# A change to a kernel

A Trainium2 kernel in raw Bass. Each change is traced through the code before it is run; then its result is given, and at the end why.

## The inputs

The reference program's inputs, by name, type and shape:

~~~text
x: float32 [4, 512, 128]
ctx_1024: float32 [4, 154, 128]
mask_1x1xSxS2_if1: int32 [1, 1, 512, 154]
L0_attn_Win: float32 [128, 256]
L0_attn_bin_: float32 [256]
L0_attn_Bp: float32 [256, 16]
L0_attn_Cp: float32 [16, 256]
L0_attn_Dp: float32 [256]
L0_attn_Wout: float32 [256, 128]
L0_attn_bout: float32 [128]
L0_xattn_Wq: float32 [128, 128]
L0_xattn_bq: float32 [128]
L0_xattn_Wk: float32 [128, 128]
L0_xattn_bk: float32 [128]
L0_xattn_Wv: float32 [128, 128]
L0_xattn_bv: float32 [128]
L0_xattn_Wo: float32 [128, 128]
L0_xattn_bo: float32 [128]
L0_ffn_router_w: float32 [8, 128]
L0_ffn_router_b: float32 [8]
L0_ffn_temperature: float32 [1]
L0_ffn_wg: float32 [8, 128, 256]
L0_ffn_wp: float32 [8, 128, 256]
L0_ffn_wo: float32 [8, 256, 128]
~~~

## The kernel

This version passes the check below. Parts that the changes do not touch are left out, as marked.

~~~python
from contextlib import ExitStack
import concourse.bass as bass
from concourse import mybir
P = 128
F32 = mybir.dt.float32
F32R = mybir.dt.float32r
BF16 = mybir.dt.bfloat16
I32 = mybir.dt.int32
ALU = mybir.AluOpType
ACT = mybir.ActivationFunctionType
AX = mybir.AxisListType
LN_EPS = 1e-5
DECAY = 0.9
ROUTE_EPS = 1e-8
TEMP_MIN = 0.1
SIGMOID_MAX = float(2 ** 60)
SINKHORN_ITERS = 3
MASKED = -float(2 ** 100)
def build_decoder(nc, x, ctx_seq, mask, Win, bin_, Bp, Cp, Dp, Wout, bout, Wq, bq, Wk, bk, Wv, bv,
                  Wo, bo, router_w, router_b, temperature, wg, wp, wo, out):
    NB, S, D = x.shape
    KEYS = ctx_seq.shape[1]
    INNER, STATE = Bp.shape
    E, _, FF = wg.shape
    H = 16
    DK = D // H
    T = S // P
    HI = INNER // P
    HF = FF // P
    K0 = P
    K1 = KEYS - K0
    Q = 32
    G = H // 4
    KPAD = K0 + Q
    PARTS = 3
    STACK = PARTS * PARTS * DK
    MROW = STACK
    DEEP = MROW + PARTS
    VC = Q
    QSCALE = float(DK) ** -0.5
    NBUF = 8
    LNS = ("mix", "att", "ffn")
    GB = 2
    GROUPS = NB // GB
    assert D == P and S == T * P and K1 <= Q and H * DK == D
    with ExitStack() as ctx:
        def sb(name, shape, dt=F32):
            return ctx.enter_context(nc.sbuf_tensor(name, shape, dt))
        def sem(name):
            return ctx.enter_context(nc.semaphore(name))
        def bank(name):
            return ctx.enter_context(nc.psum_tensor(name, [P, 512], F32))
        ident = sb("ident", [P, P])
        decay = sb("decay", [P, S])
        ident_bf = sb("ident_bf", [P, P], BF16)
# ... lines 56 to 80 left out
        mbiasT = sb("mbiasT", [P, S], BF16)
        mbiasT_rem = sb("mbiasT_rem", [P, S], BF16)
# ... lines 83 to 98 left out
        k_stack = [sb("k_stack%d" % i, [DEEP, H, KPAD], BF16) for i in range(2)]
        sig = sb("sig", [P, HI, S])
        xi_f = sb("xi_f", [P, HI, S])
        xi = [sb("xi_hi", [P, HI, S], F32R), sb("xi_lo", [P, HI, S], F32R)]
        mixT = sb("mixT", [P, S])
        x1 = sb("x1", [P, T, D])
        q_f = sb("q_f", [P, S])
        q_parts = sb("q_parts", [P, PARTS, S], BF16)
        nmax_mask = sb("nmax_mask", [P, T * KEYS])
        nmax = nmax_mask[:, 0:T * H].rearrange("p (t h) -> p t h", t=T)
        m_r = sb("m_r", [P, T, H])
        m_parts = sb("m_parts", [P, T, PARTS, H], BF16)
        mT = sb("mT", [PARTS * H, S], BF16)
        prob = sb("prob", [P, NBUF, S])
        wgp_raw = prob[:, 0:2 * E * FF // S, :].rearrange("p u n -> p (u n)").rearrange(
            "p (w e f) -> p w e f", w=2, e=E)
        wo_raw = ctx_in[:, :, :, :].rearrange("p b i d -> p (b i d)").rearrange("p (n m) -> p n m", n=2)
        ctxg = sb("ctxg", [P, 2, S])
        rz = sb("rz", [P, G, T, 4])
        cn = sb("cn", [P, T, D])
        x2 = sb("x2", [P, T, D])
        route = {n: sb("route_" + n, [P, GROUPS, T, GB, E]) for n in
                 ("diff", "exp", "log", "gate", "norm", "over", "tie", "rank", "pick", "w")}
        logit = route["pick"]
        rcol = {n: sb("rcol_" + n, [P, GROUPS, T, GB]) for n in ("max", "sum", "lse", "inv", "left", "kept", "kinv", "top")}
        top8 = sb("top8", [P, GROUPS, T, GB, 8])
        ecol_max = sb("ecol_max", [GB * E, 1])
# ... lines 126 to 132 left out
        q_stack = [sb("q_stack%d" % i, [P, H, S], BF16) for i in range(2)]
# ... lines 134 to 140 left out
        N = E * HF
        UNITS = NB * N
        NHID = 3
# ... lines 144 to 154 left out
        KCOL, VCOL, RCOL = slice(0, KEYS), slice(2 * P, 3 * P), slice(3 * P, 4 * P)
# ... lines 156 to 161 left out
        k_scr = [nc.dram_tensor("k_scr%d" % b, [PARTS, DK, H, KPAD], BF16, kind="Internal").ap() for b in range(NB)]
        w_scr = nc.dram_tensor("w_scr", [NB * E, S], F32, kind="Internal").ap()
        q_scr = [nc.dram_tensor("q_scr%d" % b, [PARTS, DK, H, S], BF16, kind="Internal").ap() for b in range(NB)]
# ... lines 165 to 204 left out
        def q_bank(b):
            return pA if b > 0 else pS2
        def score_bank(b, k):
            return pS[((NSA + NSB) * b + k) % len(pS)]
        def tokens_view(ps):
            return ps[:, 0:T * GB * E].rearrange("p (t b e) -> p t b e", t=T, b=GB)
        def f32(ap):
            return ap.bitcast(F32)
        def three_pass(eng, out_ap, lhs_hi, lhs_lo, rhs_hi, rhs_lo, start=True, stop=True):
            eng.matmul(out_ap, lhs_hi, rhs_hi, start=start, stop=False, skip_group_check=True)
            eng.matmul(out_ap, lhs_hi, rhs_lo, start=False, stop=False, skip_group_check=True)
            return eng.matmul(out_ap, lhs_lo, rhs_hi, start=False, stop=stop, skip_group_check=True)
        HEADS = [[0, 1, 2], [3, 4, 5], [6, 7, 8], [9, 10, 11], [12, 13], [14, 15]]
        SA_UNITS = [(qt, hs) for hs in HEADS for qt in range(T)]
        CHUNKS = [(0, 6), (6, 12), (12, 16)]
        NSA = len(SA_UNITS)
        SB_UNITS = [(g, j) for g in range(G) for j in (None, 0, 1, 2, 3)]
        NSB = len(SB_UNITS)
        LAG = 2
        WO_STEP = 2
        WO_STEPS = E // WO_STEP
        WO_COLS = WO_STEP * HF * D
        N_SMALL = 5
        EXPERT_STEP = 2
        EXPERT_STEPS = 2 * E // EXPERT_STEP
        EXPERTS_AT = [17, 18, 19, 20, 21, 22, 23, 24]
        BUSY_FROM = 6
        SECOND_AT = [0, 1, 2, 4, 5, 5, 5, 6]
        FIRST_QUERIES_AT = [6, 9, 9, 10, 11, 12, 13, 14, 15, 16, 16, 16]
        FIRST_KV_AT = [18, 18, 20, 25, 26, 26, 26, 27]
        FIRST_MIX_AT = [7, 7, 11, 13, 13, 14, 16, 16, 16, 17, 17, 18, 18, 19, 20, 20, 20, 21, 21,
                        25, 26, 28, 31, 32, 32, 33, 33]
        LAST_AT = [3, 3, 6, 6]
        QUERIES_AT = [0, 4, 4, 4, 7, 7, 8, 9, 10, 11, 11, 11]
        KV_AT = [15, 15, 17, 25, 26, 26, 26, 27]
        MIX_AT = [0, 0, 5, 9, 9, 9, 13, 13, 13, 13, 14, 14, 15, 15, 16, 15, 15, 16, 16,
                  19, 22, 24, 26, 27, 27, 28, 28]
        POST_AT = [12, 12, 14, 25, 26, 26, 26, 29, 33, 33, 33, 30]
        GROUP_AT = [6, 6, 9, 9]
        WO_AT = ([0, 0, 6, 9], [5, 8, 11, 14])
        OUT_T_AFTER = 2
        LEFT_AT = [0, 1, 1, 2, 2, 3, 4, 5, 5, 5, 7, 8, 8, 9, 8,
                   10, 11, 11, 11, 12, 12, 13, 14, 14, 15, 15, 15, 16, 16, 17, 18, 18, 18, 19, 19, 20, 21, 22, 23]
        ROUTER_AT = ([34, 35, 35, 36, 37, 38, 39, 40, 41, 42, 42, 43, 44, 45],
                     [0, 2, 3, 4, 6, 7, 8, 10, 12, 15])
        TM_PER = 7 + 2 + (SINKHORN_ITERS - 1) * 5
        ROUTE_STEPS = 12
        def mix_in(b):
            return [("norm_stats", b, "mix"), ("norm_scale", b, "mix"), ("norm", b, "mix"), ("norm_T", b, "mix"),
                    ("hi", b, "mix"), ("lo", b, "mix"), ("win", b, 0), ("exp_neg", b, 0), ("exp_neg", b, 1),
                    ("one_plus", b, 0), ("one_plus", b, 1), ("sigmoid", b, 0), ("sigmoid", b, 1), ("xi", b, 0),
                    ("xi", b, 1), ("xi_hi", b, 0), ("xi_lo", b, 0), ("xi_hi", b, 1), ("xi_lo", b, 1)]
        def mix_out(b):
            return [("mix_product", b, 0), ("mix_product", b, 1), ("scan", b, 0), ("mix_T", b, 0), ("x1", b, 0),
                    ("norm_stats", b, "att"), ("norm_scale", b, "att"), ("x1_bias", b, 0)]
        def queries(b):
            return [("norm", b, "att"), ("norm_T", b, "att"), ("hi", b, "att"), ("lo", b, "att"),
                    ("q_product", b, 0)] + [("q_split", b, n) for n in range(5)] + [
                ("q_park", b, 0), ("q_fetch", b, 0)]
        def keys_values(b):
            return [("ctx_T", b, 0), ("ctx_hi", b, 0), ("ctx_lo", b, 0), ("kv_product", b, 0), ("k_split", b, 0),
                    ("k_park", b, 0), ("k_fetch", b, 0), ("values", b, 0)]
        def last_group(b):
            return [("weigh", b, G - 1), ("copy_group", b, G - 1), ("by_token", b, G - 1), ("attn_norm", b, G - 1)]
        def router(grp):
            steps = [(name, grp, 0) for name in (
                "logits", "add_bias", "expert_max", "expert_exp", "expert_sum", "expert_ln", "expert_log", "col_max_T", "col_max",
                "col_max_back", "col_shift", "col_exp", "col_sum", "col_norm")]
            for it in range(1, SINKHORN_ITERS):
                steps += [("row_norm", grp, it), ("col_sum", grp, it), ("col_norm", grp, it)]
            return steps + [("gates", grp, 0), ("gates", grp, 1), ("gates", grp, 2), ("gates_T", grp, 0)]
        def post(b):
            return [("attn_T", b, 0), ("attn_hi", b, 0), ("attn_lo", b, 0), ("out_product", b, 0), ("x2", b, 0),
                    ("norm_stats", b, "ffn"), ("norm_scale", b, "ffn"), ("norm", b, "ffn"), ("norm_T", b, "ffn"),
                    ("hi", b, "ffn"), ("lo", b, "ffn"), ("residual", b, 0)]
        m0, o0, q0, kv0, m1 = mix_in(0), mix_out(0), queries(0), keys_values(0), mix_in(1)
        WIN, XI = m0.index(("win", 0, 0)), m0.index(("xi", 0, 0))
        STEPS = (m0[:1] + [("setup_win", 0, 0)] + m0[1:2] + [("ones", 0, 0)] + m0[2:3]
                 + [("setup_mix", 0, 0), ("mix_weights", 0, 0)] + m0[3:WIN] + [("mix_weights", 0, 1)] + m0[WIN:]
                 + [("setup_proj", 0, 0)] + kv0[:3] + o0[:2] + [("setup_mask", 0, 0)] + m1[:1] + o0[2:6] + kv0[3:5]
                 + o0[6:] + q0[:4] + kv0[5:] + q0[4:] + [("mask_T", 0, 0)] + m1[1:] + [("load_experts", 0, 0)])
        for b in range(NB):
            slots = [[] for _ in range(NSA + NSB + 3)]
            for u in range(NSA):
                slots[u].append(("scores_max", b, u))
            slots[NSA] += [("max_split", b, 0)]
            slots[NSA + 1] += [("max_T", b, 0)]
            slots[NSA + 2] += [("max_rows", b, 0)]
            B0 = NSA + 3
            slots[NSA] += [("keep_busy", b, 6)]
            for u in range(NSB):
                slots[B0 + u].append(("scores", b, u))
            def place(steps, at_slots):
                for step, slot in zip(steps, at_slots, strict=True):
                    slots[slot].append(step)
            if b == 0:
                place(mix_out(1), SECOND_AT)
            if b > 0:
                place(last_group(b - 1), LAST_AT)
            if b == 0:
                place([("split_experts", 0, n) for n in range(EXPERT_STEPS)], EXPERTS_AT)
            if b + 1 < NB:
# ... lines 307 to 309 left out
            if b + 1 < NB:
                place(keys_values(b + 1), FIRST_KV_AT if b == 0 else KV_AT)
            if b + 2 < NB:
                place(mix_in(b + 2) + mix_out(b + 2), FIRST_MIX_AT if b == 0 else MIX_AT)
            if b == NB - 2:
                place(router(0)[:len(ROUTER_AT[0])], ROUTER_AT[0])
            elif b == NB - 1:
                place([("load_wo", 0, i) for i in range(WO_STEPS)], WO_AT[0])
                place([("split_wo", 0, i) for i in range(WO_STEPS)], WO_AT[1])
                place(router(0)[len(ROUTER_AT[0]):], ROUTER_AT[1])
            for g in range(G - 1):
                place([("weigh", b, g), ("copy_group", b, g), ("by_token", b, g), ("attn_norm", b, g)],
                      [B0 + 5 * g + n for n in GROUP_AT])
            slots[B0 - 1] += [("keep_busy", b, 10)]
            STEPS += [step for slot in slots for step in slot]
        rest = last_group(NB - 1)[1:] + post(NB - 1) + router(1)
        left = [[step for step, at in zip(rest, LEFT_AT, strict=True) if at == u] for u in range(UNITS + LAG)]
        STEPS += last_group(NB - 1)[:1]
        for u in range(UNITS + LAG):
            if u < UNITS:
                STEPS.append(("expert_up", *divmod(u, N)))
            if u >= LAG:
                STEPS.append(("expert_down", *divmod(u - LAG, N)))
                if (u - LAG) % N == N - 1:
                    STEPS.append(("out_copy", (u - LAG) // N, 0))
            if u >= LAG + OUT_T_AFTER and (u - LAG - OUT_T_AFTER) % N == N - 1:
                STEPS.append(("out_T", (u - LAG - OUT_T_AFTER) // N, 0))
            STEPS += left[u]
# ... lines 338 to 340 left out
        def _(sp):
            sp.dma_start(res[:, 0, :, :], x[0].rearrange("(t p) d -> p t d", p=P)).then_inc(s_x[0], 16)
            sp.dma_start(win_raw, Win).then_inc(s_wwin, 16)
            sp.dma_start(bin_sb[:, :], bin_.rearrange("(h p) -> p h", p=P),
                         allow_slow_non_contiguous=True).then_inc(s_wwin, 16)
            sp.dma_start(cp_sb[:, :], Cp).then_inc(s_wmix, 16)
            sp.dma_start(bp_sb[:, :, :], Bp.rearrange("(h p) n -> p h n", p=P)).then_inc(s_wmix, 16)
            sp.dma_start(dp_sb[:, :], Dp.rearrange("(h p) -> p h", p=P),
                         allow_slow_non_contiguous=True).then_inc(s_wmix, 16)
            sp.dma_start(wout_raw, Wout.rearrange("(h p) d -> p h d", p=P)).then_inc(s_wmix, 16)
            sp.dma_start(rw_raw[:, :], router_w).then_inc(s_wmix, 16)
# ... lines 352 to 354 left out
            sp.dma_start(bv_row[:, :], bv.partition_broadcast(P)).then_inc(s_wproj, 16)
            sp.dma_start(ctx_in[:, :, 0, :], ctx_seq[:, 0:K0, :].rearrange("b k d -> k b d")).then_inc(s_ctx, 16)
            sp.dma_start(ctx_in[0:K1, :, 1, :], ctx_seq[:, K0:KEYS, :].rearrange("b k d -> k b d")).then_inc(s_ctx, 16)
            sp.dma_start(bout_sb[:, :], bout.rearrange("(p o) -> p o", o=1)).then_inc(s_wsmall, 16)
            sp.dma_start(bq_sb[:, :], bq.rearrange("(p o) -> p o", o=1)).then_inc(s_wsmall, 16)
# ... lines 360 to 363 left out
            sp.dma_start(res[:, 1, :, :], x[1].rearrange("(t p) d -> p t d", p=P)).then_inc(s_x[1], 16)
            def fetch_gate(b, e):
                sp.dma_start(w_wide[e], w_scr[E * b + e:E * b + e + 1, :].rearrange("o n -> (o n)").partition_broadcast(P)
                             ).then_inc(s_wide[e], 16)
            for step, b, n in STEPS:
# ... lines 369 to 381 left out
                                 wo[n * WO_STEP:(n + 1) * WO_STEP].rearrange("e (h p) d -> p e h d", p=P)
                                 ).then_inc(s_wo[n % 2], 16)
                elif step == "gates_T":
                    sp.wait_ge(s_wrow, b + 1)
                    sp.dma_start(w_scr[GB * E * b:GB * E * (b + 1), :], w_rows).then_inc(s_wscr, 16)
                    if b == 0:
                        sp.wait_ge(s_wscr, 16)
                        sp.wait_ge(s_x1b, NB)
                        sp.wait_ge(s_xn["att"], T * NB)
                        sp.wait_ge(s_scan, NB)
                        sp.wait_ge(s_tT["att"], NB)
                        sp.wait_ge(s_qscr, 16 * PARTS * NB)
                        for e in range(E):
                            if e == 4:
                                sp.wait_ge(s_pv, G * NB)
                            fetch_gate(0, e)
                    else:
                        sp.wait_ge(s_wscr, 32)
                        for e in range(E):
                            sp.wait_ge(s_gated, N * GB * b - N + HF * (e + 1))
                            fetch_gate(GB * b, e)
                elif step == "k_park":
                    sp.wait_ge(s_ksplit, 5 * b + 5)
                    sp.wait_ge(s_kones, 10)
                    for a in range(PARTS):
                        sp.dma_start(k_scr[b][a].rearrange("d h n -> h d n"), k_parts[:, a, :]).then_inc(s_kscr, 16)
                elif step == "k_fetch":
                    if b > 0:
                        sp.wait_ge(s_kst, 16 * PARTS * PARTS * b)
                    sp.wait_ge(s_kscr, 16 * PARTS * (b + 1))
                    if b >= 2:
                        sp.wait_ge(s_sb, NSB * (b - 1))
                    for a in range(PARTS):
                        for p_ in range(PARTS):
                            r0 = (a * PARTS + p_) * DK
                            sp.dma_start(k_stack[b % 2][r0:r0 + DK, :, :], k_scr[b][a]).then_inc(s_kst, 16)
                elif step == "q_park":
                    sp.wait_ge(s_qsplit, 5 * b + 5)
                    for p_ in range(PARTS):
                        sp.dma_start(q_scr[b][p_].rearrange("d h n -> h d n"), q_parts[:, p_, :]).then_inc(s_qscr, 16)
                elif step == "q_fetch":
                    if b > 1:
                        sp.wait_ge(s_qst, 16 * PARTS * (b - 1))
                    sp.wait_ge(s_qscr, 16 * PARTS * (b + 1))
                    if b >= 2:
                        sp.wait_ge(s_sb, NSB * (b - 1))
                    pieces = [(0, H)] if b > 0 else CHUNKS
                    for i, (h0, h1) in enumerate(pieces):
                        for a in range(PARTS):
                            rows = slice(a * PARTS * DK, (a + 1) * PARTS * DK)
                            sp.dma_start(q_stack[b % 2][rows, h0:h1, :],
                                         q_scr[b][:, :, h0:h1, :].rearrange("p d h n -> (p d) h n")
                                         ).then_inc(s_qst if b > 0 else s_qfirst[i], 16)
                elif step == "out_T":
                    sp.wait_ge(s_add, b + 1)
# ... lines 437 to 444 left out
        def _(pool):
            pool.memset(ident[:, :], 1.0).then_inc(s_ones, 1)
            pool.wait_ge(s_ones, 1)
            pool.affine_select(out=ident[:, :], in_=ident[:, :], compare_op=ALU.is_equal, fill=0.0, base=0,
                               pattern=[[-1, P]], channel_multiplier=1).then_inc(s_ident, 1)
            pool.memset(neghalf[:, :], -0.5).then_inc(s_nh, 1)
            pool.memset(all_ones[:, :], 1.0)
# ... lines 452 to 511 left out
        def _(act):
            act.add_instruction(mybir.InstLoadActFuncSet(name=nc.get_next_instruction_name(), act_func_set_id=6,
                                                         ins=[], outs=[]))
            act.wait_ge(s_ident, 1)
            act.copy(ident_bf[:, :], ident[:, :]).then_inc(s_identb, 1)
            for step, b, n in STEPS:
                if step == "setup_win":
# ... lines 519 to 527 left out
                elif step == "mask_T":
                    for n, dst in enumerate((mbiasT, mbiasT_rem)):
                        act.wait_ge(s_maskT, n + 1)
                        act.copy(dst[:, :], (pG_bf, pC_bf)[n][:, 0:S]).then_inc(s_maskTc, 1)
                elif step == "split_experts":
                    act.wait_ge(s_wgp, 32)
# ... lines 534 to 542 left out
                elif step == "norm" and n != "ffn" and b > 0:
# ... lines 544 to 549 left out
                    for t in range(T):
                        act.activation(xn[:, t, :], src[:, t, :], ACT.Identity, scale=ln[n]["rstd"][:, t:t + 1],
                                       bias=ln[n]["shift"][:, t:t + 1]).then_inc(s_xn[n], 1)
                elif step == "hi":
                    act.wait_ge(s_tT[n], b + 1)
# ... lines 555 to 564 left out
                    act.wait_ge(s_eplus, HI * b + n + 1)
                    act.activation(sig[:, n, :], sig[:, n, :], ACT.Ln).then_inc(s_lnp, 1)
                    act.wait_ge(s_lnp, HI * b + n + 1)
                    act.activation(sig[:, n, :], sig[:, n, :], ACT.Exp, scale=-1.0).then_inc(s_sig, 1)
                elif step == "xi_hi":
                    act.wait_ge(s_xi, HI * b + n + 1)
                    act.copy(xi[0][:, n, :], xi_f[:, n, :]).then_inc(s_xihi, 1)
                elif step == "max_rows":
                    act.wait_ge(s_mTp, b + 1)
                    if b > 0:
                        act.wait_ge(s_mrow, 16 * PARTS * b)
                    act.copy(mT[:, :], pT_bf[0:PARTS * H, 0:S]).then_inc(s_mTc, 1)
                    act.wait_ge(s_mTc, b + 1)
                    for p_ in range(PARTS):
                        act.dma_start(q_stack[b % 2][MROW + p_:MROW + p_ + 1, :, :],
                                      mT[p_ * H:(p_ + 1) * H, :]).then_inc(s_mrow, 16)
                elif step == "scores":
                    act.wait_ge(s_sb, NSB * b + n + 1)
                    before = NSB * b + n - NBUF
                    if before >= 0:
                        act.wait_ge(s_pv, before // 5 + 1)
                    else:
                        act.wait_ge(s_wsplit, EXPERT_STEPS)
                    act.activation(prob[:, (NSB * b + n) % NBUF, :], score_bank(b, NSA + n)[:, :], ACT.Exp
                                   ).then_inc(s_exp, 1)
                elif step == "copy_group":
                    act.wait_ge(s_pv, G * b + n + 1)
                    if G * b + n >= 2:
                        act.wait_ge(s_ctxtr, G * b + n - 1)
# ... lines 594 to 597 left out
                elif step == "split_wo":
                    act.wait_ge(s_sb, NSB * (NB - 1))
                    act.wait_ge(s_wo[n % 2], 16 * (n // 2 + 1))
                    act.copy(woP[0][:, n * WO_COLS:(n + 1) * WO_COLS], wo_raw[:, n % 2, :]).then_inc(s_wohi, 1)
# ... lines 602 to 625 left out
                                   ).then_inc(s_tmexp, 1)
                elif step == "expert_ln":
                    act.wait_ge(s_tm, TM_PER * b + 4)
                    act.activation(rcol["lse"][:, b, :, :], rcol["sum"][:, b, :, :], ACT.Ln).then_inc(s_tmln, 1)
                elif step == "col_exp":
                    act.wait_ge(s_tm, TM_PER * b + 7)
                    act.activation(route["gate"][:, b, :, :, :], route["exp"][:, b, :, :, :], ACT.Exp
                                   ).then_inc(s_gexp, 1)
        @block.vector
        def _(dve):
            dve.memset(decay[:, :], DECAY)
            dve.memset(seg[:, :], 1.0)
            dve.memset(mbias_rem[:, :, :, :], 0.0).then_inc(s_seg, 1)
            dve.wait_ge(s_seg, 1)
            dve.memset(seg[:, :].rearrange("p (t e) -> p t e", e=E)[:, :, 0:1], 0.0)
            def split3(src, parts, done, at, steps=range(4)):
                for n in steps:
                    dve.wait_ge(done, at + n)
                    if n in (0, 2):
                        last = dve.tensor_copy(parts(n // 2), src)
                    elif n == 1:
                        last = dve.tensor_tensor(src, src, parts(0), ALU.subtract)
                    else:
                        last = dve.tensor_tensor(parts(2), src, parts(1), ALU.subtract)
                    last.then_inc(done, 1)
            def normed(b, kind):
                return {"mix": res[:, b, :, :], "att": x1[:, :, :], "ffn": x2[:, :, :]}[kind]
            def wide(col):
                return col.unsqueeze(3).broadcast_to([P, T, GB, E])
            def col_wide(row):
                return row.unsqueeze(1).broadcast_to([P, T, GB, E])
            def gates(grp, part):
                def of(name):
                    return route[name][:, grp, :, :, :]
                def flat(name):
                    return of(name).rearrange("p t b e -> p (t b e)")
                def col(name):
                    return rcol[name][:, grp, :, :]
                def step(n, ins):
                    ins.then_inc(s_route, 1)
                    dve.wait_ge(s_route, ROUTE_STEPS * grp + n)
# ... lines 667 to 676 left out
                elif part == 1:
# ... lines 678 to 681 left out
                    dve.tensor_reduce(col("left"), of("over"), AX.X, ALU.add)
                    dve.tensor_scalar(col("top"), col("kept"), ROUTE_EPS, None, ALU.add)
                    step(7, dve.tensor_tensor_scan(flat("rank"), seg[:, :], flat("tie"), 0.0, ALU.mult, ALU.add))
                    dve.reciprocal(col("kinv"), col("top"))
                    step(8, dve.tensor_tensor(of("log"), of("rank"), wide(col("left")), ALU.add))
                else:
                    step(9, dve.scalar_tensor_tensor(out=flat("pick"), in0=flat("log"), scalar=2.0,
                                                     in1=flat("tie"), op0=ALU.is_le, op1=ALU.mult))
                    step(10, dve.tensor_tensor(of("diff"), of("pick"), of("over"), ALU.add))
                    step(11, dve.tensor_tensor(of("w"), of("diff"), of("norm"), ALU.mult))
                    step(12, dve.tensor_tensor(w_gate[:, :, grp * GB:(grp + 1) * GB, :], of("w"), wide(col("kinv")),
                                               ALU.mult))
            for step, b, n in STEPS:
                if step == "setup_win":
                    dve.wait_ge(s_winhi, 1)
                    dve.tensor_tensor(win[1][:, :], win_raw, f32(win[0][:, :]), ALU.subtract).then_inc(s_winsplit, 1)
                elif step == "setup_proj":
                    dve.wait_ge(s_projhi, 1)
                    dve.tensor_tensor(proj[1][:, :, :], pG[:, :].rearrange("p (n d) -> p n d", n=4),
                                      f32(proj[0][:, :, :]), ALU.subtract).then_inc(s_proj, 1)
                elif step == "setup_mix":
                    dve.wait_ge(s_rwhi, 1)
                    dve.wait_ge(s_wmix, 16 * 5)
                    dve.tensor_tensor(rwT[1][:, :], pC[:, HI * STATE:HI * STATE + E], f32(rwT[0][:, :]),
                                      ALU.subtract)
                    dve.tensor_tensor(bcprod[:, :, :], bp_sb[:, :, :],
                                      pC[:, 0:HI * STATE].rearrange("p (h n) -> p h n", h=HI), ALU.mult
                                      ).then_inc(s_bc, 1)
                elif step == "mix_weights" and n == 0:
                    dve.wait_ge(s_bc, 1)
                    dve.tensor_reduce(bc[:, :], bcprod[:, :, :], AX.X, ALU.add).then_inc(s_bc, 1)
                    for h in range(HI):
                        dve.tensor_scalar(wskip_f[:, h, :], wout_raw[:, h, :], dp_sb[:, h:h + 1], None, ALU.mult)
# ... lines 715 to 726 left out
                elif step == "setup_mask":
# ... lines 728 to 733 left out
                    dve.wait_ge(s_wsmall, 16 * N_SMALL)
                    dve.tensor_scalar(temp_c[:, :], temp_sb[:, :], TEMP_MIN, None, ALU.max).then_inc(s_bc, 1)
                    dve.wait_ge(s_bc, 5)
                    dve.reciprocal(rtemp[:, :], temp_c[:, :])
                elif step == "ctx_lo":
                    dve.wait_ge(s_chi, b + 1)
                    dve.tensor_tensor(cT[1][:, :], pT[:, 0:KEYS], f32(cT[0][:, :]), ALU.subtract)
                    dve.tensor_tensor(cR[1][:, :, 0:K1], pT[:, K0:KEYS].unsqueeze(1).broadcast_to([P, 4, K1]),
                                      f32(cR[0][:, :, 0:K1]), ALU.subtract).then_inc(s_clo, 1)
                elif step == "k_split":
                    dve.wait_ge(s_vps, b + 1)
                    dve.wait_ge(s_wproj, 16 * 6)
                    if b > 0:
                        dve.wait_ge(s_kscr, 16 * PARTS * b)
                    dve.tensor_scalar(k_f[:, :], pG[:, KCOL], bk_sb[:, 0:1], None, ALU.add).then_inc(s_ksplit, 1)
                    split3(k_f[:, :], lambda a: k_parts[:, a, 0:KEYS], s_ksplit, 5 * b + 1)
                elif step == "values":
                    dve.wait_ge(s_vps, b + 1)
                    dve.wait_ge(s_kones, 10)
                    if b >= 2:
                        dve.wait_ge(s_pv, G * (b - 1))
                    dve.tensor_tensor(v_main[:, b % 2, :, 0:DK], pG[:, VCOL].rearrange("p (h d) -> p h d", d=DK),
                                      bv_row[:, :].rearrange("p (h d) -> p h d", d=DK), ALU.add)
# ... lines 757 to 763 left out
                elif step == "norm_stats":
                    if n == "mix":
                        dve.wait_ge(s_x[b], 16)
                    else:
                        dve.wait_ge(s_x1 if n == "att" else s_x2, b + 1)
                    for t in range(T):
                        dve.bn_stats(ln[n]["stats"][:, t, :], normed(b, n)[:, t, :]).then_inc(s_stat[n], 1)
# ... lines 771 to 828 left out
                elif step == "scores_max":
                    qt, hs = SA_UNITS[n]
                    dve.wait_ge(s_sa, NSA * b + n + 1)
                    dve.tensor_reduce(nmax[:, qt, hs[0]:hs[-1] + 1],
                                      score_bank(b, n)[:, 0:len(hs) * KEYS].rearrange("p (h k) -> p h k", k=KEYS),
                                      AX.X, ALU.max, negate=True).then_inc(s_red, 1)
                elif step == "max_split":
                    dve.wait_ge(s_red, NSA * (b + 1))
                    if b > 0:
                        dve.wait_ge(s_mTp, b)
# ... lines 839 to 868 left out
                elif step == "expert_up":
# ... lines 870 to 874 left out
                    dve.scalar_tensor_tensor(out=gated[:, u % 2, :], in0=pGate[u % 2][:, :], scalar=0.0,
                                             in1=w_wide[n // HF], op0=ALU.max, op1=ALU.mult).then_inc(s_gated, 1)
                    dve.wait_ge(s_gated, u + 1)
                    dve.wait_ge(s_up, u + 1)
# ... lines 879 to 895 left out
                elif step == "expert_max":
                    done = TM_PER * b
                    src = route["norm"][:, b, :, :, :]
                    dve.wait_ge(s_tm, done + 1)
                    dve.tensor_reduce(rcol["max"][:, b, :, :], src, AX.X, ALU.max).then_inc(s_tm, 1)
                    dve.wait_ge(s_tm, done + 2)
                    dve.tensor_tensor(route["diff"][:, b, :, :, :], src, wide(rcol["max"][:, b, :, :]), ALU.subtract
# ... lines 903 to 907 left out
                elif step == "expert_log":
# ... lines 909 to 912 left out
                    dve.tensor_reduce(col_max[:, :, :], route["log"][:, b, :, :, :].rearrange("p t b e -> p b e t"),
                                      AX.X, ALU.max).then_inc(s_tm, 1)
                elif step == "col_max":
                    dve.wait_ge(s_cmT, b + 1)
                    dve.tensor_reduce(ecol_max[:, :], pSink[b][0:GB * E, 0:P], AX.X, ALU.max).then_inc(s_cm, 1)
                    dve.wait_ge(s_cm, 2 * b + 1)
                    dve.tensor_scalar(ecol_diag[:, :], ident[0:GB * E, 0:GB * E], ecol_max[:, 0:1], None, ALU.mult
# ... lines 920 to 933 left out
                elif step == "row_norm":
                    done = TM_PER * b + 9 + 5 * (n - 1)
                    gate = route["gate"][:, b, :, :, :]
                    dve.wait_ge(s_tm, done)
                    dve.tensor_reduce(rcol["sum"][:, b, :, :], gate, AX.X, ALU.add).then_inc(s_tm, 1)
                    dve.wait_ge(s_tm, done + 1)
                    dve.reciprocal(rcol["lse"][:, b, :, :], rcol["sum"][:, b, :, :]).then_inc(s_tm, 1)
# ... lines 941 to 945 left out
        def _(pe):
            pe.wait_ge(s_ident, 1)
            def transposes(dst, src):
                for t in range(T):
                    last = pe.transpose(dst[:, t * P:(t + 1) * P], src(t), ident[:, :])
                return last
            def bank_free(b, k):
                before = (NSA + NSB) * b + k - len(pS)
                if before >= 0:
                    row, k = divmod(before, NSA + NSB)
                    if k < NSA:
                        pe.wait_ge(s_red, NSA * row + k + 1)
                    else:
                        pe.wait_ge(s_exp, NSB * row + k - NSA + 1)
            def up(b, n):
                u = N * b + n
                e, hf = divmod(n, HF)
                cols = slice(hf * P, (hf + 1) * P)
                x3_b = [half[:, b, :] for half in x3]
                if u >= 2:
                    pe.wait_ge(s_gated, u - 1)
                three_pass(pe, pGate[u % 2][:, :], wgp[0][:, 0, e, cols], wgp[1][:, 0, e, cols], x3_b[0], x3_b[1]
                           ).then_inc(s_gp, 1)
                if u >= 2:
                    pe.wait_ge(s_hid, u - 1)
                three_pass(pe, pUp[u % 2][:, :], wgp[0][:, 1, e, cols], wgp[1][:, 1, e, cols], x3_b[0], x3_b[1]
                           ).then_inc(s_up, 1)
# ... lines 973 to 987 left out
            for step, b, n in STEPS:
# ... lines 989 to 993 left out
                elif step == "setup_mix":
                    pe.wait_ge(s_wmix, 16 * 5)
                    for h in range(HI):
                        pe.transpose(pC[:, h * STATE:(h + 1) * STATE], cp_sb[:, h * P:(h + 1) * P],
                                     ident[0:STATE, 0:STATE])
                    pe.transpose(pC[:, HI * STATE:HI * STATE + E], rw_raw[:, :], ident[0:E, 0:E]).then_inc(s_cpT, 1)
                elif step == "mask_T":
                    pe.wait_ge(s_identb, 1)
# ... lines 1002 to 1011 left out
                elif step == "ctx_T":
# ... lines 1013 to 1019 left out
                    pe.transpose(pT[:, 0:K0], ctx_in[:, b, 0, :], ident[:, :])
                    pe.transpose(pT[:, K0:KEYS], ctx_in[0:K1, b, 1, :], ident[0:K1, 0:K1]).then_inc(s_ctxT, 1)
                elif step == "kv_product":
                    pe.wait_ge(s_chi, b + 1)
# ... lines 1024 to 1034 left out
                    three_pass(pe, pG[:, RCOL], flat[0], flat[1], proj[0][:, 2, :], proj[1][:, 2, :],
                               start=False).then_inc(s_vps, 1)
                elif step == "norm_T":
                    if n == "ffn":
# ... lines 1039 to 1078 left out
                elif step == "mix_T":
                    pe.wait_ge(s_mixT, b + 1)
                    pe.wait_ge(s_clo, max(b, 1))
                    if b >= 2:
                        pe.wait_ge(s_mTc, b - 1)
                    transposes(pT, lambda t: mixT[:, t * P:(t + 1) * P]).then_inc(s_mixtr, 1)
                elif step == "q_product":
# ... lines 1086 to 1089 left out
                elif step == "scores_max":
# ... lines 1091 to 1107 left out
                    pe.matmul(dst[:, 0:len(hs) * KEYS].rearrange("p (h k) -> p h k", k=KEYS), ident_bf[:, :],
                              mbias[:, qt, :].unsqueeze(1).broadcast_to([P, len(hs), KEYS]),
                              start=False, stop=True, skip_group_check=True).then_inc(s_sa, 1)
                elif step == "keep_busy":
                    bank_free(b, NSA)
                    for _ in range(n):
                        pe.matmul(score_bank(b, NSA)[:, :], ident_bf[:, :], mbiasT[:, :], start=True, stop=True,
                                  skip_group_check=True)
                elif step == "max_T":
                    pe.wait_ge(s_msplit, 4 * b + 4)
                    pe.wait_ge(s_clo, min(b + 2, NB))
                    for t in range(T):
                        last = pe.transpose(pT_bf[0:PARTS * H, t * P:(t + 1) * P],
                                            m_parts[:, t, :, :].rearrange("p a h -> p (a h)"), ident_bf[:, :])
                    last.then_inc(s_mTp, 1)
                elif step == "scores":
                    g, j = SB_UNITS[n]
                    if n == 0:
                        pe.wait_ge(s_mrow, 16 * PARTS * (b + 1))
                    bank_free(b, NSA + n)
                    dst = score_bank(b, NSA + n)
                    if j is None:
                        for c in range(4):
                            pe.matmul(dst[Q * c:Q * (c + 1), :], k_stack[b % 2][:, 4 * g + c, K0:KPAD],
                                      q_stack[b % 2][0:DEEP, 4 * g + c, :], start=True, stop=False, skip_group_check=True)
                        bias = mbiasT_rem
                    else:
                        pe.matmul(dst[:, :], k_stack[b % 2][:, 4 * g + j, 0:K0], q_stack[b % 2][0:DEEP, 4 * g + j, :],
                                  start=True, stop=False, skip_group_check=True)
                        bias = mbiasT
                    pe.matmul(dst[:, :], ident_bf[:, :], bias[:, :], start=False, stop=True, skip_group_check=True
                              ).then_inc(s_sb, 1)
                elif step == "weigh":
                    pe.wait_ge(s_exp, NSB * b + 5 * n + 5)
                    pe.wait_ge(s_v, b + 1)
                    if n > 0:
                        pe.wait_ge(s_ctxc, G * b + n)
                    elif b > 0:
                        pe.wait_ge(s_x2, b)
                    u0 = NSB * b + 5 * n
                    pe.matmul(pC[:, :], v_rem[:, b % 2, n, :, :].rearrange("p j v -> p (j v)"),
                              prob[:, u0 % NBUF, :], start=True, stop=False, skip_group_check=True)
                    for j in range(4):
                        last = pe.matmul(pC[Q * j:Q * (j + 1), :], v_main[:, b % 2, 4 * n + j, :],
                                         prob[:, (u0 + 1 + j) % NBUF, :], start=False, stop=True,
                                         skip_group_check=True)
                    last.then_inc(s_pv, 1)
                elif step == "by_token":
                    pe.wait_ge(s_ctxc, G * b + n + 1)
# ... lines 1157 to 1193 left out
                elif step == "col_max_back":
                    pe.wait_ge(s_cm, 2 * b + 2)
                    pe.matmul(pSink[b][:, P:P + GB * E], all_ones[0:GB * E, :], ecol_diag[:, :], start=True, stop=True,
                              skip_group_check=True).then_inc(s_cmback, 1)
                elif step == "col_sum":
                    pe.wait_ge(s_gexp, b + 1)
# ... lines 1200 to 1213 left out
                elif step == "expert_up":
                    if (b, n) == (0, 0):
                        pe.wait_ge(s_wsplit, EXPERT_STEPS)
                        pe.wait_ge(s_exp, NSB * NB)
                        pe.wait_ge(s_wrow, 1)
                        pe.wait_ge(s_logit, 1)
# ... lines 1220 to 1227 left out
_INS = ["x", "ctx_1024", "mask_1x1xSxS2_if1", "L0_attn_Win", "L0_attn_bin_", "L0_attn_Bp", "L0_attn_Cp", "L0_attn_Dp",
# ... lines 1229 to 1231 left out
_OUTS = [((4, 512, 128), "float32")]
def kernel(**inputs):
# ... lines 1234 to 1239 left out
    for name in _INS:
        a = _np.ascontiguousarray(inputs[name])
        arrays[f"in_{name}_dram"] = a
        args.append(nc.dram_tensor(f"in_{name}_dram", a.shape, _mybir.dt.from_np(a.dtype), kind="ExternalInput").ap())
    for i, (shape, dtype) in enumerate(_OUTS):
        dt = _mybir.dt.from_np(_np.dtype(dtype))
        args.append(nc.dram_tensor(f"out_{i}_dram", shape, dt, kind="ExternalOutput").ap())
# ... lines 1247 to 1251 left out
~~~

## The check

Each version is built for the chip and then run in the instruction-level simulator with its race detector on. The run must end, and the outputs must be finite and agree with the reference within bounds. A version can fail by a data race, a semaphore race, a deadlock, NaN or inf, wrong values, a read of memory that it has not written, or a refusal by the build. The simulator fills memory that was never written with NaN and refuses most reads of bytes that still belong to an earlier tile.

## Change 1, to the kernel above

~~~diff
--- before.py
+++ after.py
@@ -109,6 +109,8 @@
         m_r = sb("m_r", [P, T, H])
         m_parts = sb("m_parts", [P, T, PARTS, H], BF16)
         mT = sb("mT", [PARTS * H, S], BF16)
+        head_rows = sb("head_rows", [PARTS * H, H], BF16)
+        rest_rows = sb("rest_rows", [PARTS * H, P], BF16)
         prob = sb("prob", [P, NBUF, S])
         wgp_raw = prob[:, 0:2 * E * FF // S, :].rearrange("p u n -> p (u n)").rearrange(
             "p (w e f) -> p w e f", w=2, e=E)
@@ -221,6 +223,7 @@
         SB_UNITS = [(g, j) for g in range(G) for j in (None, 0, 1, 2, 3)]
         NSB = len(SB_UNITS)
         LAG = 2
+        DIRECT, EARLY = 5, 3
         WO_STEP = 2
         WO_STEPS = E // WO_STEP
         WO_COLS = WO_STEP * HF * D
@@ -287,11 +290,10 @@
             slots = [[] for _ in range(NSA + NSB + 3)]
             for u in range(NSA):
                 slots[u].append(("scores_max", b, u))
-            slots[NSA] += [("max_split", b, 0)]
+            slots[NSA] += [("max_split", b, 0)] + [("scores_early", b, u) for u in range(EARLY)]
             slots[NSA + 1] += [("max_T", b, 0)]
             slots[NSA + 2] += [("max_rows", b, 0)]
             B0 = NSA + 3
-            slots[NSA] += [("keep_busy", b, 6)]
             for u in range(NSB):
                 slots[B0 + u].append(("scores", b, u))
             def place(steps, at_slots):
@@ -320,7 +322,6 @@
             for g in range(G - 1):
                 place([("weigh", b, g), ("copy_group", b, g), ("by_token", b, g), ("attn_norm", b, g)],
                       [B0 + 5 * g + n for n in GROUP_AT])
-            slots[B0 - 1] += [("keep_busy", b, 10)]
             STEPS += [step for slot in slots for step in slot]
         rest = last_group(NB - 1)[1:] + post(NB - 1) + router(1)
         left = [[step for step, at in zip(rest, LEFT_AT, strict=True) if at == u] for u in range(UNITS + LAG)]
@@ -391,15 +392,26 @@
                         sp.wait_ge(s_scan, NB)
                         sp.wait_ge(s_tT["att"], NB)
                         sp.wait_ge(s_qscr, 16 * PARTS * NB)
-                        for e in range(E):
-                            if e == 4:
-                                sp.wait_ge(s_pv, G * NB)
+                        for e in range(E // 2):
                             fetch_gate(0, e)
                     else:
                         sp.wait_ge(s_wscr, 32)
                         for e in range(E):
                             sp.wait_ge(s_gated, N * GB * b - N + HF * (e + 1))
                             fetch_gate(GB * b, e)
+                elif step == "max_rows":
+                    sp.wait_ge(s_mTc, b + 1)
+                    if b > 0:
+                        sp.wait_ge(s_mrow, 16 * PARTS * b)
+                    if b >= 2:
+                        sp.wait_ge(s_sb, NSB * (b - 1))
+                    for p_ in range(PARTS):
+                        sp.dma_start(q_stack[b % 2][MROW + p_:MROW + p_ + 1, :, :],
+                                     mT[p_ * H:(p_ + 1) * H, :]).then_inc(s_mrow, 16)
+                elif step == "weigh" and (b, n) == (NB - 1, G - 1):
+                    sp.wait_ge(s_pv, G * NB)
+                    for e in range(E // 2, E):
+                        fetch_gate(0, e)
                 elif step == "k_park":
                     sp.wait_ge(s_ksplit, 5 * b + 5)
                     sp.wait_ge(s_kones, 10)
@@ -574,10 +586,6 @@
                     if b > 0:
                         act.wait_ge(s_mrow, 16 * PARTS * b)
                     act.copy(mT[:, :], pT_bf[0:PARTS * H, 0:S]).then_inc(s_mTc, 1)
-                    act.wait_ge(s_mTc, b + 1)
-                    for p_ in range(PARTS):
-                        act.dma_start(q_stack[b % 2][MROW + p_:MROW + p_ + 1, :, :],
-                                      mT[p_ * H:(p_ + 1) * H, :]).then_inc(s_mrow, 16)
                 elif step == "scores":
                     act.wait_ge(s_sb, NSB * b + n + 1)
                     before = NSB * b + n - NBUF
@@ -635,6 +643,7 @@
         def _(dve):
             dve.memset(decay[:, :], DECAY)
             dve.memset(seg[:, :], 1.0)
+            dve.memset(rest_rows[:, :], 0.0)
             dve.memset(mbias_rem[:, :, :, :], 0.0).then_inc(s_seg, 1)
             dve.wait_ge(s_seg, 1)
             dve.memset(seg[:, :].rearrange("p (t e) -> p t e", e=E)[:, :, 0:1], 0.0)
@@ -692,6 +701,14 @@
                     step(12, dve.tensor_tensor(w_gate[:, :, grp * GB:(grp + 1) * GB, :], of("w"), wide(col("kinv")),
                                                ALU.mult))
             for step, b, n in STEPS:
+                if step == "max_split" and b == 0:
+                    dve.wait_ge(s_ident, 1)
+                    dve.tensor_reduce(head_rows[:, :],
+                                      ident[0:PARTS * H, 0:PARTS * H].rearrange("p (a h) -> p h a", a=PARTS),
+                                      AX.X, ALU.max)
+                    firsts = ident[0:PARTS * H, 0:PARTS * H].rearrange("p (a h) -> p h a", a=PARTS)[:, 0:4, :]
+                    dve.tensor_reduce(rest_rows[:, :].rearrange("p (c k) -> p c k", c=4)[:, :, 0:K1],
+                                      firsts.unsqueeze(2).broadcast_to([PARTS * H, 4, K1, PARTS]), AX.X, ALU.max)
                 if step == "setup_win":
                     dve.wait_ge(s_winhi, 1)
                     dve.tensor_tensor(win[1][:, :], win_raw, f32(win[0][:, :]), ALU.subtract).then_inc(s_winsplit, 1)
@@ -957,6 +974,27 @@
                         pe.wait_ge(s_red, NSA * row + k + 1)
                     else:
                         pe.wait_ge(s_exp, NSB * row + k - NSA + 1)
+            def score_products(b, n, rows):
+                g, j = SB_UNITS[n]
+                whole = rows == DEEP
+                bank_free(b, NSA + n)
+                dst = score_bank(b, NSA + n)
+                if j is None:
+                    for c in range(4):
+                        pe.matmul(dst[Q * c:Q * (c + 1), :], k_stack[b % 2][0:rows, 4 * g + c, K0:KPAD],
+                                  q_stack[b % 2][0:rows, 4 * g + c, :], start=True, stop=False, skip_group_check=True)
+                    bias = mbiasT_rem
+                else:
+                    pe.matmul(dst[:, :], k_stack[b % 2][0:rows, 4 * g + j, 0:K0],
+                              q_stack[b % 2][0:rows, 4 * g + j, :], start=True, stop=False, skip_group_check=True)
+                    bias = mbiasT
+                return pe.matmul(dst[:, :], ident_bf[:, :], bias[:, :], start=False, stop=whole, skip_group_check=True)
+            def less_max(b, n):
+                g, j = SB_UNITS[n]
+                assert g == 0
+                rows = rest_rows[:, :] if j is None else head_rows[:, j:j + 1].broadcast_to([PARTS * H, P])
+                return pe.matmul(score_bank(b, NSA + n)[:, :], rows, mT[:, :],
+                                 start=False, stop=True, skip_group_check=True)
             def up(b, n):
                 u = N * b + n
                 e, hf = divmod(n, HF)
@@ -1120,23 +1158,18 @@
                         last = pe.transpose(pT_bf[0:PARTS * H, t * P:(t + 1) * P],
                                             m_parts[:, t, :, :].rearrange("p a h -> p (a h)"), ident_bf[:, :])
                     last.then_inc(s_mTp, 1)
+                elif step == "scores_early":
+                    score_products(b, n, STACK)
                 elif step == "scores":
-                    g, j = SB_UNITS[n]
                     if n == 0:
+                        pe.wait_ge(s_mTc, b + 1)
+                    elif n == DIRECT:
                         pe.wait_ge(s_mrow, 16 * PARTS * (b + 1))
-                    bank_free(b, NSA + n)
-                    dst = score_bank(b, NSA + n)
-                    if j is None:
-                        for c in range(4):
-                            pe.matmul(dst[Q * c:Q * (c + 1), :], k_stack[b % 2][:, 4 * g + c, K0:KPAD],
-                                      q_stack[b % 2][0:DEEP, 4 * g + c, :], start=True, stop=False, skip_group_check=True)
-                        bias = mbiasT_rem
-                    else:
-                        pe.matmul(dst[:, :], k_stack[b % 2][:, 4 * g + j, 0:K0], q_stack[b % 2][0:DEEP, 4 * g + j, :],
-                                  start=True, stop=False, skip_group_check=True)
-                        bias = mbiasT
-                    pe.matmul(dst[:, :], ident_bf[:, :], bias[:, :], start=False, stop=True, skip_group_check=True
-                              ).then_inc(s_sb, 1)
+                    if n >= EARLY:
+                        last = score_products(b, n, STACK if n < DIRECT else DEEP)
+                    if n < DIRECT:
+                        last = less_max(b, n)
+                    last.then_inc(s_sb, 1)
                 elif step == "weigh":
                     pe.wait_ge(s_exp, NSB * b + 5 * n + 5)
                     pe.wait_ge(s_v, b + 1)
~~~

### Trace

**1. Hunks in order.**
- Two new SBUF tensors, `head_rows` [48, 16] BF16 and `rest_rows` [48, 128] BF16: 32 + 256 bytes a partition.
- New constants `DIRECT, EARLY = 5, 3`.
- Slot NSA gains `scores_early` for u = 0..2. Both `keep_busy` placements go.
- SP: `gates_T` of group 0 fetches only e < E // 2. A new `max_rows` branch issues the `s_mrow` DMAs. A new `weigh` branch at (NB-1, G-1) fetches the rest.
- ACT: `max_rows` loses its `s_mTc` wait and its DMAs.
- DVE: a memset of `rest_rows`, and two `tensor_reduce` at `max_split`, b == 0.
- PE: helpers `score_products` and `less_max`. `scores` is split into early, late and direct forms, with waits on `s_mTc` and `s_mrow`.

**2. Constants.** D = 128 and H = 16 give DK = 8, STACK = 72, MROW = 72, DEEP = 75. S = 512 gives T = 4, so NSA = 6·4 = 24 and NSB = 20. EXPERTS_AT has 8 entries and EXPERT_STEPS = E, so E = 8 and E // 2 = 4. SB_UNITS 0..4 are (0, None), (0, 0), ..., (0, 3), so DIRECT = 5 covers exactly g = 0 and `assert g == 0` holds.

**3. Do the selector rows hold the right numbers?** `ident[0:48, 0:48]` viewed as p h a gives ident[p, 16a + h]. The max over a is 1 exactly where p % 16 == h. mT row p is m_parts part a, head h, with p = 16a + h, from `"p a h -> p (a h)"`. Column j of `head_rows` therefore sums the three parts of head j. For `rest_rows`, firsts is [48, 4, 3], broadcast to [48, 4, K1, 3] and reduced to [48, 4, K1]. It lands at columns 32c + k, k < K1, matching output rows `Q * c`. Zero and one are exact in bf16, and max accumulates nothing. The values are sound.

**4. Padding rows k ≥ K1.** `rest_rows` is zero there, so the maximum is not added in unit 0. Those scores become the product of the padded keys plus `mbiasT_rem`. Old and new versions can differ in these rows only if the old product added the maximum there. The lines that fill the padding of `k_parts` and `v_rem` are left out. The valid output cannot have depended on a pad row carrying -max, since that value does not underflow by itself. A row without it stays finite where the padded keys are zero. No printed line points to a failure.

**5. Who orders the writes of the new tensors?** The memset of `rest_rows` precedes the `mbias_rem` memset, which increments `s_seg`, and `dve.wait_ge(s_seg, 1)` follows. The later reduce over it is ordered. The reduces wait for `s_ident`. They carry no increment, but VectorE is a strict FIFO, as the Trainium skill's PSUM page states. The later `max_split` instructions increment `s_msplit`. PE waits `s_msplit, 4 * b + 4` in `max_T`, before any `less_max`. The new block is its own `if`, so the real `max_split` branch still runs.

**6. The matmul operands.** `less_max` has lhsT [48, 128] and rhs mT [48, 512], both bf16 from partition 0, with output [128, 512] fp32 in one bank. `head_rows[:, j:j+1].broadcast_to(...)` is a stationary operand with column step 0. The TensorE page gives a step range of -1,023 to 1,024 for fast loading, which includes 0. The operand is legal on what is stated.

**7. Accumulation.** Early unit 0 issues four products with start=True in quadrants 0..3, then the bias with start=False, stop=False, and later `less_max` with start=False. Each `first_mm` clears only its own bank and quadrant, and nothing else starts a group in that bank before `less_max`, provided the bank stays reserved. Units 3 and 4 use STACK rows and then `less_max`. Units 5..19 use DEEP with the max rows and no `less_max`. Each unit gets its max once and one `s_sb` increment.

**8. Bank reservation.** `score_products` calls `bank_free(b, NSA + n)`. The length of pS is on a left-out line; `pS2` suggests at least three. With 4, b = 0 and n = 0, 1, 2: before = 20, 21, 22, so `s_red` ≥ 21, 22, 23. With 3 it is 22, 23, 24. All come from the DVE's `scores_max`, which needs none of the early work. At b = 3 the row is 3 and the same k applies. Unit 3 waits `s_red` 24 or, with three banks, `s_exp` 1 of the batch, after unit 0's `s_sb`. No cycle appears.

**9. Inputs of the early products.** They read k_stack and q_stack rows 0..71. The preceding 24 `scores_max` units read the same stacks on PE; their waits are left out. The removed `keep_busy` at the same slot read `mbiasT` with no wait of its own, so an earlier order existed. For `mbiasT_rem`: `mask_T` precedes `m1[1:]` on ACT, whose `hi` outputs PE must consume for batch 1's product, covering both copies.

**10. mT reuse.** PE now reads mT in units 0..4 after `s_mTc` ≥ b + 1. ACT's copy for b + 1 waits `s_mTp` ≥ b + 2, from a `max_T` behind those matmuls in PE's order, and matmuls complete in order. It also waits `s_mrow` ≥ 48(b + 1), the DMA reads. Both readers are closed.

**11. q_stack max rows.** SP waits `s_mTc` ≥ b + 1, `s_mrow` ≥ 48b, and for b ≥ 2 `s_sb` ≥ 20(b - 1). For b = 2 that is 20: batch 0's scores, the last readers of that buffer, are done. PE waits 48(b + 1) at n = 5. As each batch's three DMAs follow a full count, no wait can be met by a mixture.

**12. Can SP block before `max_rows`?** For b = 3, `gates_T` lies at slot 15 and `max_rows` at 26. The old wait `s_pv, G * NB` inside `gates_T` would have needed batch 3's weighing, hence `s_mrow`; it is moved to the `weigh` step (3, 3), after all scores. Of the waits left at slot 15, `s_x1b`, `s_xn`, `s_scan`, `s_tT` and `s_qscr` come from mix_out(3), placed in b = 1, and queries(3), placed in b = 2 up to slot 11, and `s_wscr` from SP's own DMA right before it. `s_wrow` comes from the group's own step. k_fetch(b + 1) at slot 26 follows `max_rows` in the list and waits only `s_sb` ≥ 20b. No cycle.

**13. The moved fetches.** e = 4..7 keep `s_pv` ≥ 16 and still follow the waits of `gates_T` on SP. The `weigh` step (3, 3) is in STEPS before the first `expert_up` and before `gates_T` of group 1, so each `s_wide` still counts its first 16 first.

**14. Weighing.** No failing access was found. The riskiest new access is the read of mT and `head_rows` by `less_max`, closed by `pe.wait_ge(s_mTc, b + 1)` and the `s_msplit` wait in `max_T`. Residual doubt lies in the left-out bank list and padding lines. The forecast is a pass.

Verdict before the run: it passes the check (chance of passing: 82 in 100).

### Result

The version passed the check. It also gave the right result on a Trainium2 chip.

## Why change 1 passed

A near version deadlocked:

~~~text
DeadlockException: Deadlock detected!
simulate(): machine quiescent with 15 timeline(s) still parked — deadlock:
  Core 0: DVE is stuck at I-1585 (TensorReduce, kernel.py:704): ident_ready (Sem108) is 1 and must be >= 2. Everything found on this core that adds to it has run; PL I-314 (TensorScalarAffineSelect, kernel.py:458) is the last in program order.
  Core 0: PE is stuck at I-3059 (EventSemaphore,
~~~

From that version to this one:

~~~diff
--- before.py
+++ after.py
@@ -393,7 +393,5 @@
                         sp.wait_ge(s_tT["att"], NB)
                         sp.wait_ge(s_qscr, 16 * PARTS * NB)
-                        for e in range(E):
-                            if e == 4:
-                                sp.wait_ge(s_pv, G * NB)
+                        for e in range(E // 2):
                             fetch_gate(0, e)
                     else:
@@ -411,4 +409,8 @@
                         sp.dma_start(q_stack[b % 2][MROW + p_:MROW + p_ + 1, :, :],
                                      mT[p_ * H:(p_ + 1) * H, :]).then_inc(s_mrow, 16)
+                elif step == "weigh" and (b, n) == (NB - 1, G - 1):
+                    sp.wait_ge(s_pv, G * NB)
+                    for e in range(E // 2, E):
+                        fetch_gate(0, e)
                 elif step == "k_park":
                     sp.wait_ge(s_ksplit, 5 * b + 5)
@@ -701,5 +703,5 @@
             for step, b, n in STEPS:
                 if step == "max_split" and b == 0:
-                    dve.wait_ge(s_ident, 2)
+                    dve.wait_ge(s_ident, 1)
                     dve.tensor_reduce(head_rows[:, :],
                                       ident[0:PARTS * H, 0:PARTS * H].rearrange("p (a h) -> p h a", a=PARTS),
~~~

The easiest places to break were two waits, and the near version differs in both.

The message's fault is the DVE wait before the new reduces over `ident`. It says "ident_ready (Sem108) is 1 and must be >= 2" and that everything that adds to it has run, the Pool affine select last. That semaphore is `s_ident`: line 704 of the near version is the reduce right after `dve.wait_ge(s_ident, 2)`, and the affine select that the message names increments it. The only printed increment is `.then_inc(s_ident, 1)` on the affine select, so `dve.wait_ge(s_ident, 2)` can never be met. This version waits for 1, which is enough because that select is the last writer of `ident`. The rule comes from code and message: a threshold must not exceed the sum of all increments.

The near version also kept `sp.wait_ge(s_pv, G * NB)` inside `gates_T`, a second fault, a cycle that its run never reached (not run). `gates_T` of group 0 stands at slot 15 of batch 3, while SP now issues `max_rows` at slot 26. PE at `n == DIRECT` waits for `s_mrow` 192, with 144 reached, and `s_pv` 16 needs batch 3's last `weigh`. SP would have blocked its own DMAs. In the kernel before the change the ACT queue issued those DMAs, which protected the same wait. Here it follows step `weigh` (3, 3).

The trace in hindsight. Step 12 decided the case for the moved fetches: it named the `s_pv` cycle and the line that avoids it. The trace did not count `s_ident`. Step 5 says only "The reduces wait for `s_ident`", though that threshold is what stopped the near version; one increment meets a wait for 1.

Step 12 is false in "waits only `s_sb` ≥ 20b": `k_fetch(b+1)` also waits for `s_kst` 144(b+1) and `s_kscr` 48(b+2). SP's own earlier DMAs supply both, so its conclusion stands.

Steps 4, 8 and 9 rested on left-out lines or a guess: the padding, the number of score banks, and the waits for the stacks and `mbiasT_rem`. The pass settles these for this run.

To carry over. When a change adds a wait on an existing semaphore, sum every increment of it and compare the threshold. When it moves DMAs to another queue, look for earlier waits on that queue that need those DMAs' results.
